# A change to a kernel

A Trainium2 kernel in raw Bass. Each change is traced through the code before it is run; then its result is given, and at the end why.

## The inputs

From the reference program:

~~~python
kernel_name = 'mk_xattn_ffn_d1_seqx_r4_87dd29'
~~~

The reference program's inputs, by name, type and shape:

~~~text
x: float32 [4, 512, 512]
ctx_1024: float32 [4, 512, 256]
L0_xattn_in_proj_w: float32 [512, 256]
L0_xattn_conv_w: float32 [512, 4]
L0_xattn_conv_b: float32 [512]
L0_xattn_x_proj_w: float32 [48, 512]
L0_xattn_dt_proj_w: float32 [512, 16]
L0_xattn_dt_proj_b: float32 [512]
L0_xattn_A_log: float32 [512, 16]
L0_xattn_D: float32 [512]
L0_ffn_w_gate: float32 [2048, 512]
L0_ffn_w_up: float32 [2048, 512]
L0_ffn_w_down: float32 [512, 2048]
L0_ffn_ln_weight: float32 [2048]
~~~

## The kernel

This version passes the check below. Parts that the changes do not touch are left out, as marked.

~~~python
from contextlib import ExitStack
import concourse.bass as bass
from concourse import mybir
F32 = mybir.dt.float32
BF16 = mybir.dt.bfloat16
ALU = mybir.AluOpType
ACT = mybir.ActivationFunctionType
AX = mybir.AxisListType
P = 128
NB, L, E = 4, 512, 512
DM, DS, DR, TAPS = 256, 16, 16, 4
KE = E // P
KL = L // P
KM = DM // P
INNER = 2048
KI = INNER // P
NJ = INNER // 512
TILES = NB * KL
B_AT, C_AT, XD = 32, 48, 64
LN_EPS, Q_EPS, RMS_EPS = 1e-5, 1e-5, 1e-6
EARLY = 3
RING = 4
DIAG = (1, 4, 6, 11, 13, 15)
MAGIC = 1.5 * 2.0 ** 23
WELEMS = float(INNER * E)
class Steps:
    def __init__(self, eng, sem):
        self.eng, self.sem, self.n = eng, sem, 0
    def done(self, ins):
        ins.then_inc(self.sem, 1)
        self.n += 1
    def wait(self):
        self.eng.wait_ge(self.sem, self.n)
def tile(n):
    return 0 <= n < TILES
def mixer_ffn(nc, x, ctx_t, in_t, conv_w, conv_b, xp_t, dt_t, dt_b, a_log, d_skip, w_all, ln_w, out):
    es = ExitStack()
    with es:
        def sb(name, shape, dt=F32):
            return es.enter_context(nc.sbuf_tensor(name, shape, dt))
        def sem(name):
            return es.enter_context(nc.semaphore(name))
        arena = sb("arena", [P, 203 * 256])
        def part(at, kib):
            return arena[:, at * 256:(at + kib) * 256]
# ... lines 46 to 48 left out
        def gate_rows(b):
            return x_all[:, b * KL:(b + 1) * KL, :]
# ... lines 51 to 57 left out
        W_AT = ((128, 136, 144, 152), (64, 72, 80, 88), (96, 104, 96, 104))
        WD_AT = (32, 40, 48, 56)
        def w_full(at):
            return part(at, 8)
        def w_cut(at):
            return part(at, 8).bitcast(BF16).rearrange("p (h a n) -> p h a n", h=2, a=2)[:, :, 0, :]
        def halves(ap):
            return ap.rearrange("p (h n) -> p h n", h=2)
# ... lines 66 to 75 left out
        def wd(c):
            return w_cut(WD_AT[c // 4])[:, c % 4 // 2, c % 2 * 512:c % 2 * 512 + 512]
# ... lines 78 to 114 left out
        ps = es.enter_context(nc.psum_tensor("ps", [P, 8, 512], F32))
        G_BANK, U_BANK, DOWN_BANK = (4, 6, 0), (5, 7, 1), (2, 3)
        ps_q = ps[:, 6:8, :].rearrange("p a n -> p (a n)").bitcast(BF16).rearrange("p (k n) -> p k n", k=KI)
        def ps_end(half):
            return ps[:, half, :].bitcast(BF16).rearrange("p (k n) -> p k n", k=KI // 2)
        c_dram = nc.dram_tensor("c_rows", [NB, DS, L], F32).ap()
        wq_dram = nc.dram_tensor("w_ternary", [8, P, INNER], BF16).ap()
        names = """consts_loaded proj_loaded conv_loaded in_loaded started consts_set act_consts dve_consts
# ... lines 123 to 125 left out
            w_staged wd_scaled wd_cut a_ready dA_ready dB_ready dBu_ready scan_done p_ready p_added y_done y_gated
            lnw_loaded wg_loaded wu_loaded var_ready rstd_ready bias_ready xn_ready s1_ready x_rounded q1_ready p_last
            g_psum u_psum sg_ready h_ready ssq_ready p2_ready aq_ready tq_ready q_ready
            identb_ready qT_psum qT_copied qT_end ssq_end_ready fin_end down_psum down_scaled fin_done dve_steps act_steps pool_steps""".split()
        S = {n: sem(n) for n in names}
# ... lines 131 to 140 left out
        LAST = NB * DS - 1
        ACT_SUMMED, DVE_SUMMED = (4, 5, 5), (0, 3, 7)
        DVE_CUT, ACT_CUT = ((0, 1), (0, 2), (1, 0)), ((0, 0), (0, 3), (1, 1), (1, 2), (1, 3))
        FFN_STEPS = range(TILES)
        END = TILES - 1
        def hold(eng, *waits):
            for name, v in zip(waits[0::2], waits[1::2]):
                if v > 0:
                    eng.wait_ge(S[name] if isinstance(name, str) else name, v)
        UNIT_USERS = (("conv", 0, 0), ("conv", 0, 1), ("conv", 1, 0), ("conv", 1, 1), ("conv", 2, 0), ("conv", 2, 1),
# ... lines 151 to 154 left out
        def two(kind, b, h):
            at = UNIT_USERS.index((kind, b, h)) % 3 * 2
            return ps[:, at:at + 2, :]
        def unit_read(kind, b, h):
            n = b * 2 + h + 1
            return {"conv": ("conv_steps", n * 6), "dt": ("delta_ready", delta_count(b, h)), "z": ("szT_ready", n),
                    "du": ("duT_ready", n)}[kind]
        def delta_count(b, h):
            return b // 2 * 4 + h * 2 + b % 2 + 1
        def is_diag(k):
            return k % DS in DIAG
        def slot(k):
            return len([j for j in range(k) if is_diag(j) == is_diag(k)]) % 2
        def slot_free(k):
            same = [j for j in range(k) if is_diag(j) == is_diag(k)]
            return same[-2] * KE + KE if len(same) > 1 else 0
        def xn(t):
            return xn_early[:, t, :] if t < EARLY else xn_late[:, t % 2, :]
        def q1(t):
            return (q1_early if t < EARLY else q1_late)[:, t % EARLY, :]
        def added(k, half):
            if k % DS == DS - 1 and half == 1:
                return "y_done", (k // DS + 1) * KL
            return "p_added", k * 2 + half + 1 - k // DS
        def flat(ap):
            return ap.rearrange("p k l -> p (k l)")
        block = es.enter_context(nc.Block())
        @block.sync
        def _(sp):
            def load(dst, src, s):
                sp.dma_start(dst, src).then_inc(S[s], 16)
            ctx_v = ctx_t.rearrange("(k p) n -> p k n", p=P)
            x_v = x.rearrange("b (k p) n -> p b k n", p=P)
            def load_x(b):
                sp.dma_start(gate_rows(b), x_v[:, b, :, :]).then_inc(x_loaded[b], 16)
            def load_ctx(b):
                sp.dma_start(ctx[:, :, b * L:b * L + L], ctx_v[:, :, b * L:b * L + L]).then_inc(ctx_loaded[b], 16)
            load_ctx(0)
            load(in_s, in_t.rearrange("(k p) n -> p k n", p=P), "in_loaded")
            load(cw[:], conv_w.rearrange("(k p) n -> p k n", p=P), "conv_loaded")
            with nc.allow_non_contiguous_dma("one column for each channel"):
                load(cb[:], conv_b.rearrange("(k p) -> p k", p=P), "conv_loaded")
            load_x(0)
            def load_weight(w, k):
                sp.dma_start(w_full(W_AT[w][k]), w_all[w * 4 + k, :, :]).then_inc(w_loaded[w][k], 16)
            def store_weight(w, k):
                if (w, k) in ACT_CUT:
                    sp.wait_ge(S["w_staged_act"], ACT_CUT.index((w, k)) + 1)
                else:
                    sp.wait_ge(S["w_staged"], DVE_CUT.index((w, k)) + 1)
                sp.dma_start(halves(wq_dram[w * 4 + k, :, :]), w_cut(W_AT[w][k])).then_inc(wq_stored[w][k], 16)
            def store_c(g):
                sp.wait_ge(S["xdbl_ready"], g + 1)
                for j in range(2):
                    sp.dma_start(c_dram[2 * g + j, :, :], xdbl[j * XD + C_AT:j * XD + XD, g, :]
                                 ).then_inc(S["c_stored"], 16)
            load_weight(0, 0)
            load_ctx(1)
            load_weight(0, 1)
            load_weight(0, 2)
            load_ctx(2)
            load_weight(0, 3)
            load_x(1)
            load_ctx(3)
            load_weight(1, 0)
            load_weight(1, 1)
            load_x(2)
            load_weight(1, 2)
            load_weight(1, 3)
            load_x(3)
            load(a_neg[:], a_log.rearrange("(k p) n -> p k n", p=P), "consts_loaded")
            with nc.allow_non_contiguous_dma("one column for each channel"):
                load(dsk[:], d_skip.rearrange("(k p) -> p k", p=P), "consts_loaded")
            store_weight(0, 0)
            store_weight(0, 1)
            sp.wait_ge(S["in_proj_done"], NB * 2)
            load_weight(2, 0)
            load_weight(2, 1)
            store_weight(0, 2)
            store_c(0)
            store_c(1)
            store_weight(0, 3)
            sp.wait_ge(S["w_summed"], 4)
            load_weight(2, 2)
            store_weight(1, 0)
            sp.wait_ge(S["w_summed"], 5)
            load_weight(2, 3)
            store_weight(1, 1)
            store_weight(1, 2)
            store_weight(1, 3)
            sp.wait_ge(S["c_stored"], 16 * NB)
            def load_c(k):
                s, n = k % 2, k // 2
                hold(sp, "p_ready", k - 1)
                sp.dma_start(c_bc[:, s, :], c_dram[k // DS, k % DS, :].partition_broadcast(P)
                             ).then_inc(c_loaded[s], 16)
            load_c(0)
            load_c(1)
            def load_ternary(dst, w, k, s):
                sp.wait_ge(wq_stored[w][k], 16)
                load(dst[:, k, :], wq_dram[w * 4 + k, :, :], s)
            def load_down(k):
                sp.dma_start(w_full(WD_AT[k]), w_all[8 + k, :, :]).then_inc(wd_loaded[k], 16)
            def turn_q1(t):
                sp.wait_ge(S["q1_ready"], t + 1)
                sp.dma_start(q1T[:, t, :, :], q1(t), transpose=True).then_inc(q1T_done[t], 16)
            def turn_q(t):
                sp.wait_ge(S["q_ready"], t + 1)
                hold(sp, "down_psum", t - 1)
                sp.dma_start(q2T[:, t % 2, :, :], q2[:, t % 2, :], transpose=True).then_inc(qT_done[t % 2], 16)
            out_v = out.rearrange("b (k p) n -> p (b k) n", p=P)
            for b in range(NB):
                for n in range(DS):
                    if b * DS + n > 1:
                        load_c(b * DS + n)
                    if n >= 4 and n % 2 == 0 and n < 12 and b > 0:
                        k = n // 2 - 2
                        sp.wait_ge(S["y_gated"], b * KL)
                        if b == 1:
                            load_ternary(wg, 0, k, "wg_loaded")
                        if b == 2:
                            load_ternary(wu, 1, k, "wu_loaded")
                        if b == 3 and k < 2:
                            load_down(k)
                        if b == 3 and k == 2:
                            load(lnw, ln_w.partition_broadcast(P), "lnw_loaded")
                    if b == 3 and n == 12:
                        hold(sp, *added(b * DS + 8, 0))
                        load_down(3)
                    if b == 3 and n in (9, 13):
                        turn_q1(n // 4 - 2)
            sp.wait_ge(S["dA_ready"], NB * DS * KE)
            load_down(2)
            def store_out(t):
                if t == END:
                    sp.wait_ge(S["fin_end"], 1)
                else:
                    sp.wait_ge(S["fin_done"], t + 1)
                sp.dma_start(out_v[:, t, :], o_s[:, t % 2, :]).then_inc(out_stored[t % 2], 16)
            turn_q1(2)
            for t in range(TILES + 3):
                if tile(t - 3):
                    store_out(t - 3)
                if tile(t - 1) and t - 1 < END - 1:
                    turn_q(t - 1)
                if tile(t + 2) and t + 2 >= EARLY:
                    turn_q1(t + 2)
            for s in range(2):
                sp.wait_ge(out_stored[s], 16 * (TILES // 2))
        @block.gpsimd
        def _(pool):
            own = Steps(pool, S["pool_steps"])
            own.done(nc.gpsimd.memset(ident[:], 0.0))
            own.wait()
            nc.gpsimd.affine_select(out=ident[:], in_=ident[:], compare_op=ALU.not_equal, fill=1.0, base=0,
                                    pattern=[[-1, P]], channel_multiplier=1).then_inc(S["consts_set"], 1)
            nc.gpsimd.memset(mhalf[:], -0.5).then_inc(S["consts_set"], 1)
            own.done(nc.gpsimd.memset(row16[:], 0.0))
            own.wait()
            own.done(nc.gpsimd.affine_select(out=row16[:], in_=row16[:], compare_op=ALU.not_equal, fill=1.0, base=-DR,
                                             pattern=[[0, 1]], channel_multiplier=1))
            own.wait()
            nc.gpsimd.affine_select(out=row16[:], in_=row16[:], compare_op=ALU.not_equal, fill=1.0, base=-XD - DR,
                                    pattern=[[0, 1]], channel_multiplier=1).then_inc(S["consts_set"], 1)
            def load(dst, src, s):
                nc.gpsimd.dma_start(dst, src).then_inc(S[s], 16)
            xp_v = xp_t.rearrange("(k p) n -> p k n", p=P)
            pool.wait_ge(S["started"], 1)
            load(xp_s[:, :, 0:DR], xp_v[:, :, 0:DR], "proj_loaded")
            load(xp_s[:, :, B_AT:XD], xp_v[:, :, DR:DR + 2 * DS], "proj_loaded")
            for at in (0, XD):
                load(dt_s[at:at + DR, :], dt_t, "proj_loaded")
                load(dt_s[at + DR:at + DR + 1, :], dt_b.rearrange("(a n) -> a n", a=1), "proj_loaded")
            def x_power(b):
                pool.wait_ge(S["x_var"], b + 1)
                nc.gpsimd.tensor_tensor(rstd_x[:, b, :], var_x[:, b, :], mhalf[:, 0:KE],
                                        ALU.pow).then_inc(S["x_rstd"], 1)
                pool.wait_ge(S["x_rstd"], b + 1)
            def x_norm(b):
                for k in range(KE):
                    row = x_all[:, b * KE + k, :]
                    nc.gpsimd.tensor_scalar(row, row, mv_x[:, b, k, 0:1], rstd_x[:, b, k:k + 1], ALU.subtract,
                                            ALU.mult).then_inc(S["x_normed"], 1)
            def du(b):
                pool.wait_ge(S["delta_ready"], delta_count(b, 1))
                if b < 2:
                    pool.wait_ge(wq_stored[0][b], 16)
                else:
                    pool.wait_ge(S["duT_psum"], (b - 2) * 2 + 2)
                nc.gpsimd.tensor_tensor(du_s[:, b % 2, :, :], delta_u[:, b, 0, :, :], delta_u[:, b, 1, :, :],
                                        ALU.mult).then_inc(S["du_ready"], 1)
            for b in range(3):
                x_power(b)
                x_norm(b)
            du(0)
            du(1)
            x_power(3)
            x_norm(3)
            du(2)
            du(3)
            pool.wait_ge(S["consts_loaded"], 16 * 2)
            for k in range(KE):
                nc.gpsimd.tensor_scalar(skip[:, k, :], ident[:], dsk[:, k:k + 1], None,
                                        ALU.mult).then_inc(S["skip_ready"], 1)
            def product(k):
                s = k % 2
                pool.wait_ge(c_loaded[s], (k // 2 + 1) * 16)
                pool.wait_ge(S["scan_done"], k * KE + KE)
                nc.gpsimd.tensor_tensor(hs[:, k % RING, :, :], hs[:, k % RING, :, :],
                                        c_bc[:, s:s + 1, :].to_broadcast([P, KE, L]),
                                        ALU.mult).then_inc(S["p_ready"], 1)
            x_v = x.rearrange("b (k p) n -> p b k n", p=P)
            def add_x(b):
                pool.wait_ge(S["y_gated"], (b + 1) * KL)
                nc.gpsimd.dma_start(gate_rows(b), x_v[:, b, :, :], accum_op=ALU.add).then_inc(x1_added[b], 16)
            def power(n, first, last):
                hold(pool, "var_ready", n)
                nc.gpsimd.tensor_tensor(rstd2[:, first:last], var2[:, first:last], mhalf[:, first:last],
                                        ALU.pow).then_inc(S["rstd_ready"], 1)
            for b in range(NB):
                for n in range(DS):
                    if b * DS + n < LAST:
                        product(b * DS + n)
                    if n == 3 and b > 0:
                        add_x(b - 1)
                    if b == NB - 1 and n % 4 == 0 and n // 4 < EARLY:
                        power(n // 4 + 1, 0, 1)
                    if b == NB - 1 and n in (6, 10):
                        t = n // 4 - 1
                        pool.wait_ge(S["x_rounded"], t + 1)
                        nc.gpsimd.tensor_scalar(q1(t), xn(t), MAGIC, 127.0, ALU.subtract,
                                                ALU.min).then_inc(S["q1_ready"], 1)
            add_x(NB - 1)
            def weigh(t, s, half):
                hold(pool, "h_ready", t * 4 + 2 * half + 2, "q_ready", t - 1)
                w = slice(half * 1024, half * 1024 + 1024)
                nc.gpsimd.tensor_tensor(p2[:, s, w], h2[:, s, w], lnw[:, w], ALU.mult).then_inc(S["p2_ready"], 1)
            def weigh_end(j):
                hold(pool, "h_ready", END * 4 + j + 1, "q_ready", END - 1)
                w = slice(j * 512, j * 512 + 512)
                nc.gpsimd.tensor_tensor(p2[:, END % 2, w], h2[:, END % 2, w], lnw[:, w],
                                        ALU.mult).then_inc(S["p2_ready"], 1)
            def add_rows(t):
                pool.wait_ge(S["down_scaled"], t + 1)
                nc.gpsimd.tensor_tensor(o_s[:, t % 2, :], o_s[:, t % 2, :], x_all[:, t, :],
                                        ALU.add).then_inc(S["fin_done"], 1)
            pool.wait_ge(S["lnw_loaded"], 16)
            for t in FFN_STEPS:
                if tile(t - 1) or tile(t + 3):
                    power(EARLY + t + 1, 0 if tile(t + 3) else 1, 2 if tile(t - 1) else 1)
                if t < END:
                    weigh(t, t % 2, 0)
                    weigh(t, t % 2, 1)
                    if tile(t - 2):
                        add_rows(t - 2)
            for j in range(NJ):
                weigh_end(j)
            power(EARLY + END + 2, 1, 2)
            add_rows(END - 2)
            add_rows(END - 1)
        @block.scalar
        def _(act):
            own = Steps(act, S["act_steps"])
            act.wait_ge(S["conv_loaded"], 16 * 2)
            def last_tap(b, h):
                act.wait_ge(S["in_proj_done"], b * 2 + h + 1)
                for j in range(2):
                    k = 2 * h + j
                    nc.scalar.activation(delta_u[:, b, 1, k, :], two("conv", b, h)[:, j, :], ACT.Identity,
                                         bias=cb[:, k:k + 1],
                                         scale=cw[:, k, TAPS - 1:TAPS]).then_inc(S["tap0_done"], 1)
            def silu_u(b):
                act.wait_ge(S["conv_steps"], (b + 1) * 12)
                u = flat(delta_u[:, b, 1])
                nc.scalar.activation(u, u, ACT.Silu).then_inc(S["u_ready"], 1)
            def silu_z(b, h):
                act.wait_ge(S["szT_psum"], b * 2 + 2)
                nc.scalar.activation(gate_rows(b)[:, 2 * h:2 * h + 2, :], two("z", b, h),
                                     ACT.Silu).then_inc(S["szT_ready"], 1)
            def sum_weight(w, k):
                act.wait_ge(w_loaded[w][k], 16)
                own.done(nc.scalar.activation(w_junk, w_full(W_AT[w][k]), ACT.Abs,
                                              accum_out=wstat[:, w * 4 + k:w * 4 + k + 1]))
                own.wait()
                act.sem_inc(S["w_summed_act"], 1)
            def scale_weight(w, k):
                act.wait_ge(S["w_inv_ready"], w + 1)
                nc.scalar.activation(w_full(W_AT[w][k]), w_full(W_AT[w][k]), ACT.Identity, bias=magic[:],
                                     scale=winv[:, w:w + 1]).then_inc(S["w_scaled"], 1)
            def cut_weight(w, k):
                act.wait_ge(S["w_scaled"], w * 4 + k + 1)
                nc.scalar.activation(w_cut(W_AT[w][k]), halves(w_full(W_AT[w][k])), ACT.Sign,
                                     bias=minus_magic[:]).then_inc(S["w_staged_act"], 1)
            def keep_xdbl(g):
                act.wait_ge(S["xdbl_psum"], g + 1)
                nc.scalar.activation(xdbl[:, g, :], ps[:, 6, :], ACT.Identity,
                                     bias=row16[:]).then_inc(S["xdbl_ready"], 1)
            def keep_bT(g):
                act.wait_ge(S["bT_psum"], g + 1)
                nc.scalar.activation(bT[:, 2 * g:2 * g + 2, :, :], ps[:, 7, :].rearrange(
                    "p (k j n) -> p j k n", k=KL, j=2)[:, :, :, B_AT:C_AT], ACT.Copy).then_inc(S["bT_ready"], 1)
            def softplus(b, h):
                act.wait_ge(S["v_psum"], delta_count(b, h))
                nc.scalar.activation(delta_u[:, b, 0, 2 * h:2 * h + 2, :], two("dt", b, h),
                                     ACT.Softplus).then_inc(S["delta_ready"], 1)
            act.preload_act_table_set("silu_and_others")
            last_tap(0, 0)
            sum_weight(0, 0)
            last_tap(0, 1)
            sum_weight(0, 1)
            last_tap(1, 0)
            sum_weight(0, 2)
            last_tap(1, 1)
            sum_weight(0, 3)
            last_tap(2, 0)
            silu_u(0)
            act.wait_ge(S["dve_consts"], 2)
            scale_weight(0, 0)
            silu_u(1)
            last_tap(2, 1)
            last_tap(3, 0)
            cut_weight(0, 0)
            scale_weight(0, 1)
            sum_weight(1, 2)
            scale_weight(0, 2)
            last_tap(3, 1)
            act.wait_ge(S["consts_set"], 3)
            keep_xdbl(0)
            silu_u(2)
            scale_weight(0, 3)
            silu_u(3)
            cut_weight(0, 3)
            act.preload_act_table_set("softplus")
            softplus(0, 0)
            softplus(1, 0)
            keep_xdbl(1)
            softplus(0, 1)
            softplus(1, 1)
            keep_bT(0)
            softplus(2, 0)
            softplus(3, 0)
            softplus(2, 1)
            scale_weight(1, 0)
            softplus(3, 1)
            keep_bT(1)
            act.preload_act_table_set("silu_and_others")
            silu_z(0, 0)
            silu_z(0, 1)
            scale_weight(1, 1)
            scale_weight(1, 2)
            silu_z(1, 0)
            cut_weight(1, 1)
            silu_z(1, 1)
# ... lines 508 to 520 left out
            def norm(t):
                hold(act, "bias_ready", t + 1, "q1_ready", t - 1 if t > EARLY + 1 else 0)
                nc.scalar.activation(xn(t), x_all[:, t, :], ACT.Identity, bias=bia[:],
                                     scale=rstd2[:, 0:1]).then_inc(S["xn_ready"], 1)
            for b in range(NB):
                for n in range(DS):
# ... lines 527 to 538 left out
                    for i in range(KE):
                        hold(act, "scan_done", (k - 2) * KE + i + 1)
                        nc.scalar.activation(dA[:, s, i, :], delta_u[:, b, 0, i, :], ACT.Exp,
                                             scale=a_neg[:, i, n:n + 1]).then_inc(S["dA_ready"], 1)
                    if b == NB - 1 and n >= 4 and n % 4 == 0:
                        norm(n // 4 - 1)
                    if b == NB - 1 and n >= 6 and n % 4 == 2:
                        t = n // 4 - 1
                        act.wait_ge(S["s1_ready"], t + 1)
                        nc.scalar.activation(xn(t), xn(t), ACT.Identity, bias=magic[:],
                                             scale=s1[:]).then_inc(S["x_rounded"], 1)
            act.preload_act_table_set("silu_and_others")
            act.wait_ge(S["w_inv_ready"], 3)
            DOWN_ORDER = (0, 1, 3, 2)
            def scale_down(n):
                k = DOWN_ORDER[n]
                act.wait_ge(wd_loaded[k], 16)
                nc.scalar.activation(w_full(WD_AT[k]), w_full(WD_AT[k]), ACT.Identity, bias=magic[:],
                                     scale=winv[:, 2:3]).then_inc(S["wd_scaled"], 1)
            def cut_down(n):
                k = DOWN_ORDER[n]
                act.wait_ge(S["wd_scaled"], n + 1)
                nc.scalar.activation(w_cut(WD_AT[k]), halves(w_full(WD_AT[k])), ACT.Sign,
                                     bias=minus_magic[:]).then_inc(S["wd_cut"], 1)
            def round_x(t):
                act.wait_ge(S["s1_ready"], t + 1)
                nc.scalar.activation(xn(t), xn(t), ACT.Identity, bias=magic[:], scale=s1[:]).then_inc(S["x_rounded"], 1)
            for n in range(2):
                scale_down(n)
                cut_down(n)
            scale_down(2)
            def scale_rows(t):
                hold(act, "down_psum", t + 1, out_stored[t % 2], t // 2 * 16)
                nc.scalar.activation(o_s[:, t % 2, :], ps[:, DOWN_BANK[t % 2], :], ACT.Copy,
                                     scale=dsc[:, t:t + 1]).then_inc(S["down_scaled"], 1)
            def silu(t, j):
                i = t * 4 + j
                hold(act, "g_psum", i + 1, "h_ready", i - 1)
                nc.scalar.activation(sg[:, j % 2, :], ps[:, G_BANK[i % 3], :], ACT.Silu,
                                     scale=scales[:, t, 0:1]).then_inc(S["sg_ready"], 1)
            for t in FFN_STEPS:
# ... lines 580 to 600 left out
                if tile(t - 1):
                    hold(act, "aq_ready", t)
                    nc.scalar.activation(p2[:, 1 - s, :], p2[:, 1 - s, :], ACT.Identity, bias=magic[:],
                                         scale=aq[:, t - 1:t]).then_inc(S["tq_ready"], 1)
                if tile(t + 2) and t + 2 >= EARLY:
                    round_x(t + 2)
                if tile(t):
# ... lines 608 to 628 left out
        def _(dve):
            own = Steps(dve, S["dve_steps"])
            def step(ins):
                own.done(ins)
                own.wait()
            nc.vector.memset(xp_s, 0.0).then_inc(S["started"], 1)
            step(nc.vector.memset(ones[:], 1.0))
            nc.vector.memset(magic[:], MAGIC).then_inc(S["dve_consts"], 1)
            nc.vector.memset(minus_magic[:], -MAGIC).then_inc(S["dve_consts"], 1)
            def conv(b, h):
                v = delta_u[:, b, 1, :, :]
# ... lines 640 to 651 left out
            def sum_weight(w, k):
                dve.wait_ge(w_loaded[w][k], 16)
                nc.vector.tensor_reduce(out=wstat[:, w * 4 + k:w * 4 + k + 1], in_=w_full(W_AT[w][k]), axis=AX.X,
                                        op=ALU.add, apply_absolute_value=True).then_inc(S["w_summed"], 1)
            def mean_weight(w):
                dve.wait_ge(S["w_total"], w + 1)
                m = wmean[:, w:w + 1]
                nc.vector.tensor_reduce(out=wsum[:, w:w + 1], in_=ps[:, 7, 0:4], axis=AX.X,
                                        op=ALU.add).then_inc(S["w_added"], 1)
                dve.wait_ge(S["w_added"], w + 1)
                nc.vector.tensor_scalar(m, wsum[:, w:w + 1], 1.0 / WELEMS, Q_EPS, ALU.mult,
                                        ALU.max).then_inc(S["w_mean_done"], 1)
                dve.wait_ge(S["w_mean_done"], w + 1)
                nc.vector.reciprocal(winv[:, w:w + 1], m).then_inc(S["w_inv_ready"], 1)
            def cut_weight(w, k):
                dve.wait_ge(S["w_scaled"], w * 4 + k + 1)
                out = w_cut(W_AT[w][k])
                nc.vector.tensor_scalar(out, halves(w_full(W_AT[w][k])), MAGIC, 1.0, ALU.subtract,
                                        ALU.min).then_inc(S["w_cut"], 1)
                dve.wait_ge(S["w_cut"], DVE_CUT.index((w, k)) + 1)
                nc.vector.tensor_scalar(out, out, -1.0, None, ALU.max).then_inc(S["w_staged"], 1)
            def x_stats(b):
                dve.wait_ge(x_loaded[b], 16)
                for k in range(KE):
                    own.done(nc.vector.bn_stats(bst_x[:, k, :], x_all[:, b * KE + k, :]))
                own.wait()
                for k in range(KE):
                    own.done(nc.vector.bn_aggr(mv_x[:, b, k, :], bst_x[:, k, :]))
                own.wait()
                nc.vector.tensor_scalar(var_x[:, b, :], mv_x[:, b, :, 1], LN_EPS, None,
                                        ALU.add).then_inc(S["x_var"], 1)
            def keep_duT(b, h):
                dve.wait_ge(wq_stored[1][b], 16)
                dve.wait_ge(S["duT_psum"], b * 2 + h + 1)
                nc.vector.tensor_copy(turned[:, b, 2 * h:2 * h + 2, :], two("du", b, h)).then_inc(S["duT_ready"], 1)
# ... lines 687 to 708 left out
            keep_duT(0, 0)
            keep_duT(0, 1)
            sum_weight(2, 2)
            sum_weight(2, 3)
            keep_duT(1, 0)
            mean_weight(2)
            keep_duT(1, 1)
            keep_duT(2, 0)
            keep_duT(2, 1)
            keep_duT(3, 0)
            keep_duT(3, 1)
            nc.vector.tensor_copy(identb[:], ident[:]).then_inc(S["identb_ready"], 1)
            dve.wait_ge(S["act_consts"], 1)
            nc.vector.tensor_scalar(a_neg[:], a_neg[:], -1.0, None, ALU.mult).then_inc(S["a_ready"], 1)
            for k in range(4):
                dve.wait_ge(wq_stored[0][k], 16)
            def scan(k):
                for i in range(KE):
                    if k >= RING:
                        hold(dve, *added(k - RING, i // 2))
                    dve.wait_ge(S["dA_ready"], k * KE + i + 1)
                    dve.wait_ge(S["dBu_ready"], k * KE + i + 1)
                    nc.vector.tensor_tensor_scan(out=hs[:, k % RING, i, :], data0=dA[:, k % 2, i, :],
                                                 data1=ps[:, 4 + i, :], initial=0.0, op0=ALU.mult,
                                                 op1=ALU.add).then_inc(S["scan_done"], 1)
                    if k >= DS and k % DS == 2 and i == 1:
                        gate_y(k // DS - 1)
            def gate_y(b):
                for c in range(KL):
                    row = x_all[:, b * KL + c, :]
                    dve.wait_ge(S["y_done"], b * KL + c + 1)
                    nc.vector.tensor_tensor(row, ps[:, c, :], row, ALU.mult).then_inc(S["y_gated"], 1)
            def variance(n, chain):
                if n is not None:
                    dve.wait_ge(x1_added[n // KL], 16)
                    step(nc.vector.bn_stats(bst[:], x_all[:, n, :]))
                    own.done(nc.vector.bn_aggr(mv[:], bst[:]))
                if chain is not None:
                    dve.wait_ge(S["ssq_ready"], chain + 1)
                    own.done(nc.vector.tensor_scalar(var2[:, 1:2], ssq[:, chain:chain + 1], scales[:, chain, 1:2],
                                                     1.0 / INNER, ALU.mult, ALU.mult))
                own.wait()
                if n is not None:
                    own.done(nc.vector.tensor_scalar(var2[:, 0:1], mv[:, 1:2], LN_EPS, None, ALU.add))
                if chain is not None:
                    own.done(nc.vector.tensor_scalar(var2[:, 1:2], var2[:, 1:2], scales[:, chain, 1:2], RMS_EPS,
                                                     ALU.mult, ALU.add))
                own.wait()
                dve.sem_inc(S["var_ready"], 1)
            def bias(n):
                dve.wait_ge(S["rstd_ready"], n)
                nc.vector.tensor_scalar(bia[:], mv[:, 0:1], rstd2[:, 0:1], -1.0, ALU.mult,
                                        ALU.mult).then_inc(S["bias_ready"], 1)
            def scale_hidden(h):
                one = slice(h, h + 1)
                dve.wait_ge(S["rstd_ready"], EARLY + h + 2)
                own.wait()
                own.done(nc.vector.tensor_scalar(crm[:, one], rstd2[:, 1:2], scales[:, h, 1:2], None, ALU.mult))
                if h == END:
                    own.done(nc.vector.tensor_scalar(amax[:, one], half_max[:, 0:1], half_max[:, 1:2],
                                                     half_max[:, 2:3], ALU.max, ALU.max))
                else:
                    own.done(nc.vector.tensor_scalar(amax[:, one], half_max[:, 0:1], half_max[:, 1:2], None, ALU.max))
                own.wait()
                step(nc.vector.tensor_scalar(mx[:, one], amax[:, one], crm[:, one], Q_EPS, ALU.mult, ALU.max))
                step(nc.vector.reciprocal(aq[:, one], mx[:, one]))
                nc.vector.tensor_scalar(aq[:, one], aq[:, one], crm[:, one], 127.0, ALU.mult,
                                        ALU.mult).then_inc(S["aq_ready"], 1)
                own.done(nc.vector.tensor_scalar(dsc[:, one], mx[:, one], 1.0 / 127.0, wmean[:, 2:3], ALU.mult,
                                                 ALU.mult))
            def scale_row(x):
                own.wait()
                dve.wait_ge(S["xn_ready"], x + 1)
                step(nc.vector.tensor_reduce(out=am[:], in_=xn(x), axis=AX.X, op=ALU.max, apply_absolute_value=True))
                step(nc.vector.tensor_scalar(am[:], am[:], Q_EPS, None, ALU.max))
                own.done(nc.vector.reciprocal(s1[:], am[:]))
                for w in range(2):
                    own.done(nc.vector.tensor_scalar(scales[:, x, w:w + 1], wmean[:, w:w + 1], am[:], 1.0 / 127.0,
                                                     ALU.mult, ALU.mult))
                own.wait()
                step(nc.vector.tensor_scalar(s1[:], s1[:], 127.0, None, ALU.mult))
                dve.sem_inc(S["s1_ready"], 1)
            def cut_x(t):
                dve.wait_ge(S["x_rounded"], t + 1)
                if t >= 2 * EARLY:
                    dve.wait_ge(q1T_done[t - EARLY], 16)
                nc.vector.tensor_scalar(q1(t), xn(t), MAGIC, 127.0, ALU.subtract, ALU.min).then_inc(S["q1_ready"], 1)
            def biggest(t, half):
                dve.wait_ge(S["p2_ready"], t * 2 + half + 1)
                own.done(nc.vector.tensor_reduce(
                    out=half_max[:, half:half + 1], in_=p2[:, t % 2, half * 1024:half * 1024 + 1024], axis=AX.X,
                    op=ALU.max, apply_absolute_value=True))
            def biggest_end(part_of, first, last):
                dve.wait_ge(S["p2_ready"], END * 2 + last)
                own.done(nc.vector.tensor_reduce(
                    out=half_max[:, part_of:part_of + 1], in_=p2[:, END % 2, first * 512:last * 512], axis=AX.X,
                    op=ALU.max, apply_absolute_value=True))
            def gated_up(t, j):
                dve.wait_ge(S["sg_ready"], t * 4 + j + 1)
                dve.wait_ge(S["u_psum"], t * 4 + j + 1)
                nc.vector.tensor_tensor(h2[:, t % 2, j * 512:(j + 1) * 512], sg[:, j % 2, :], ps[:, U_BANK[(t * 4 + j) % 3], :],
                                        ALU.mult).then_inc(S["h_ready"], 1)
            for b in range(NB):
                for n in range(DS):
                    scan(b * DS + n)
                    t = n // 4
                    if b == NB - 1 and n % 4 == 0 and t > 0:
                        scale_row(t - 1)
                    if b == NB - 1 and n % 4 == 0 and t < EARLY:
                        variance(t, None)
                    if b == NB - 1 and n % 4 == 2 and t < EARLY:
                        bias(t + 1)
            dve.wait_ge(S["p_ready"], LAST)
            dve.wait_ge(c_loaded[LAST % 2], (LAST // 2 + 1) * 16)
            dve.wait_ge(S["scan_done"], LAST * KE + KE)
            for half in range(2):
                rows = slice(2 * half, 2 * half + 2)
                nc.vector.tensor_tensor(hs[:, LAST % RING, rows, :], hs[:, LAST % RING, rows, :],
                                        c_bc[:, LAST % 2:LAST % 2 + 1, :].to_broadcast([P, 2, L]),
                                        ALU.mult).then_inc(S["p_last"], 1)
            cut_x(2)
            gated_up(0, 0)
            gate_y(NB - 1)
            for t in FFN_STEPS:
                s = t % 2
                if tile(t) and t > 0:
                    gated_up(t, 0)
                if tile(t - 1) or tile(t + 3):
                    variance(t + 3 if tile(t + 3) else None, t - 1 if tile(t - 1) else None)
                if tile(t - 1):
                    biggest(t - 1, 1)
                if tile(t):
                    gated_up(t, 1)
                x_row = t + 2 if tile(t + 2) and t + 2 >= EARLY else None
                if tile(t - 1):
                    scale_hidden(t - 1)
                if x_row is not None:
                    scale_row(x_row)
                if tile(t + 3):
                    bias(EARLY + t + 1)
                if tile(t):
                    gated_up(t, 2)
                if t == END:
                    biggest_end(0, 0, 2)
                if tile(t - 1):
                    dve.wait_ge(S["tq_ready"], t)
                    hold(dve, qT_done[1 - s], (t - 1) // 2 * 16)
                    nc.vector.tensor_scalar(q2[:, 1 - s, :], p2[:, 1 - s, :], MAGIC, 127.0, ALU.subtract,
                                            ALU.min).then_inc(S["q_ready"], 1)
                if x_row is not None:
                    cut_x(x_row)
                gated_up(t, 3)
                if t < END:
                    biggest(t, 0)
            biggest_end(1, 2, 3)
            dve.wait_ge(S["ssq_ready"], END + 1)
            step(nc.vector.tensor_scalar(var_end[:], ssq[:, END:END + 1], scales[:, END, 1:2], 1.0 / INNER, ALU.mult,
                                         ALU.mult))
            own.done(nc.vector.tensor_scalar(var_end[:], var_end[:], scales[:, END, 1:2], RMS_EPS, ALU.mult, ALU.add))
            dve.wait_ge(S["ssq_end_ready"], 1)
            own.done(nc.vector.tensor_scalar(ssq_end[:], ssq_end[:], scales[:, END, 1:2], 1.0 / INNER, ALU.mult,
                                             ALU.mult))
            own.wait()
            step(nc.vector.tensor_scalar(var2[:, 1:2], ssq_end[:], scales[:, END, 1:2], var_end[:], ALU.mult, ALU.add))
            dve.sem_inc(S["var_ready"], 1)
            biggest_end(2, 3, 4)
            scale_hidden(END)
            dve.wait_ge(qT_done[END % 2], END // 2 * 16)
            for half in range(2):
                w = slice(half * 1024, half * 1024 + 1024)
                dve.wait_ge(S["tq_ready"], END + half + 1)
                nc.vector.tensor_scalar(q2[:, END % 2, w], p2[:, END % 2, w], MAGIC, 127.0, ALU.subtract,
                                        ALU.min).then_inc(S["q_ready"], 1)
            dve.wait_ge(S["qT_psum"], 3)
            nc.vector.tensor_copy(q2T[:, END % 2, 8:16, :], ps_end(1)).then_inc(S["qT_end"], 1)
            dve.wait_ge(S["down_psum"], TILES)
            dve.wait_ge(out_stored[END % 2], END // 2 * 16)
            nc.vector.scalar_tensor_tensor(out=o_s[:, END % 2, :], in0=ps[:, DOWN_BANK[END % 2], :],
                                           scalar=dsc[:, END:END + 1], in1=x_all[:, END, :], op0=ALU.mult,
                                           op1=ALU.add).then_inc(S["fin_end"], 1)
        @block.tensor
        def _(pe):
            mm = nc.tensor.matmul
            def take(kind, b, h):
                before = UNIT_USERS.index((kind, b, h)) - 3
                if before >= 0:
                    hold(pe, *unit_read(*UNIT_USERS[before]))
                return two(kind, b, h)
            def conv(b, h):
                pe.wait_ge(ctx_loaded[b], 16)
                to = take("conv", b, h)
                for j in range(2):
                    k = 2 * h + j
                    for c in range(KM):
                        last = mm(to[:, j, :], in_s[:, c, k * P:(k + 1) * P], ctx[:, c, b * L:(b + 1) * L],
                                  start=(c == 0), stop=(c == KM - 1))
                last.then_inc(S["in_proj_done"], 1)
            def project(g):
                pe.wait_ge(S["u_ready"], 2 * g + 2)
                hold(pe, "xdbl_ready", g)
                for k in range(KE):
                    for j in range(2):
                        last = mm(ps[j * XD:j * XD + XD, 6, :], xp_s[:, k, :], delta_u[:, 2 * g + j, 1, k, :],
                                  start=(k == 0), stop=(k == KE - 1))
                last.then_inc(S["xdbl_psum"], 1)
            def turn_xdbl(g):
                pe.wait_ge(S["xdbl_ready"], g + 1)
                for c in range(KL):
                    last = nc.tensor.transpose(ps[:, 7, c * P:(c + 1) * P], xdbl[:, g, c * P:(c + 1) * P], ident[:])
                last.then_inc(S["bT_psum"], 1)
            def delta_in(b, h):
                pe.wait_ge(S["xdbl_ready"], b // 2 + 1)
                to = take("dt", b, h)
                rows = slice(b % 2 * XD, b % 2 * XD + DR + 1)
                for i in range(2):
                    k = 2 * h + i
                    last = mm(to[:, i, :], dt_s[rows, k * P:(k + 1) * P], xdbl[rows, b // 2, :], start=True, stop=True)
                last.then_inc(S["v_psum"], 1)
            def turn_z(b, h):
                pe.wait_ge(S["x_normed"], b * KE + KE)
                to = take("z", b, h)
                for j in range(2):
                    c = 2 * h + j
                    for k in range(KE):
                        last = nc.tensor.transpose(to[:, j, k * P:(k + 1) * P],
                                                   x_all[:, b * KE + k, c * P:(c + 1) * P], ident[:])
                last.then_inc(S["szT_psum"], 1)
            def turn_du(b, h):
                pe.wait_ge(S["du_ready"], b + 1)
                to = take("du", b, h)
                for j in range(2):
                    c = 2 * h + j
                    for k in range(KE):
                        last = nc.tensor.transpose(to[:, j, k * P:(k + 1) * P],
                                                   du_s[:, b % 2, k, c * P:(c + 1) * P], ident[:])
                last.then_inc(S["duT_psum"], 1)
            def total(w):
                hold(pe, "w_summed_act", ACT_SUMMED[w], "w_summed", DVE_SUMMED[w])
                mm(ps[:, 7, 0:4], ones[:], wstat[:, w * 4:w * 4 + 4], start=True, stop=True).then_inc(S["w_total"], 1)
            pe.wait_ge(S["in_loaded"], 16)
            conv(0, 0)
# ... lines 950 to 997 left out
            def turn(k, i):
                pe.wait_ge(S["dB_ready"], k * KL + KL)
                hold(pe, "scan_done", (k - 1) * KE + i + 1)
                for c in range(KL):
                    to = ps[:, 4 + i, c * P:(c + 1) * P]
                    if is_diag(k):
                        last = mm(to, turned[:, k // DS, c, i * P:(i + 1) * P], dgB[:, slot(k), c, :], start=True,
                                  stop=True)
                    else:
                        last = nc.tensor.transpose(to, dB[:, slot(k), c, i * P:(i + 1) * P], ident[:])
                last.then_inc(S["dBu_ready"], 1)
            def add(k, i):
# ... lines 1010 to 1014 left out
                for c in range(KL):
                    if n == 0 and i == 0:
                        hold(pe, "y_gated", (b - 1) * KL + c + 1)
                    last = mm(ps[:, c, i * P:(i + 1) * P], hs[:, k % RING, i, c * P:(c + 1) * P], ident[:],
                              start=(n == 0 and i == 0), stop=(n == DS - 1), is_transpose=True,
                              skip_group_check=True)
                    if n == DS - 1 and i == KE - 1:
                        last.then_inc(S["y_done"], 1)
                    elif c == KL - 1 and i % 2 == 1:
                        last.then_inc(S["p_added"], 1)
            def add_skip(b, i, c):
                if b == 0 and c == 0:
                    pe.wait_ge(S["skip_ready"], i + 1)
                mm(ps[:, c, i * P:(i + 1) * P], delta_u[:, b, 1, i, c * P:(c + 1) * P], skip[:, i, :], start=False,
                   stop=False, skip_group_check=True)
# ... lines 1030 to 1040 left out
            def gate_and_up(t, j):
                i = t * 4 + j
                if j == 0:
                    pe.wait_ge(q1T_done[t], 16)
                hold(pe, "h_ready", i - 2)
                for bank, w, done in ((G_BANK[i % 3], wg, "g_psum"), (U_BANK[i % 3], wu, "u_psum")):
                    for c in range(KE):
                        last = mm(ps[:, bank, :], q1T[:, t, c, :], w[:, c, j * 512:(j + 1) * 512],
                                  start=(c == 0), stop=(c == KE - 1))
                    last.then_inc(S[done], 1)
            def down(t, first, end):
                hold(pe, "down_scaled", t - 1)
                for c in range(first, end):
                    last = mm(ps[:, DOWN_BANK[t % 2], :], q2T[:, t % 2, c, :], wd(c), start=(c == 0), stop=(c == KI - 1))
                if end == KI:
                    last.then_inc(S["down_psum"], 1)
# ... lines 1057 to 1064 left out
            for t in FFN_STEPS:
                for j in range(NJ):
                    if tile(t) and t * 4 + j > 1:
                        gate_and_up(t, j)
                    if j == 2 and tile(t - 2):
                        pe.wait_ge(qT_done[t % 2], ((t - 2) // 2 + 1) * 16)
                        pe.wait_ge(S["wd_cut"], 4)
                        down(t - 2, 0, KI)
            def turn_end(t, to, first):
                for c in range(to.shape[1]):
                    last = nc.tensor.transpose(to[:, c, :], q2[:, t % 2, (first + c) * P:(first + c + 1) * P], identb[:])
                last.then_inc(S["qT_psum"], 1)
# ... lines 1077 to 1092 left out
def kernel(**inputs):
# ... lines 1094 to 1115 left out
    args = [nc.dram_tensor(k, v.shape, mybir.dt.from_np(v.dtype), kind="ExternalInput").ap() for k, v in arrays.items()]
    out = nc.dram_tensor("out", (NB, L, E), F32, kind="ExternalOutput").ap()
# ... lines 1118 to 1120 left out
~~~

## The check

Each version is built for the chip and then run in the instruction-level simulator with its race detector on. The run must end, and the outputs must be finite and agree with the reference within bounds. A version can fail by a data race, a semaphore race, a deadlock, NaN or inf, wrong values, a read of memory that it has not written, or a refusal by the build. The simulator fills memory that was never written with NaN and refuses most reads of bytes that still belong to an earlier tile.

## Change 1, to the kernel above

~~~diff
--- before.py
+++ after.py
@@ -281,8 +281,8 @@
                     if b == 3 and n == 12:
                         hold(sp, *added(b * DS + 8, 0))
                         load_down(3)
-                    if b == 3 and n in (9, 13):
-                        turn_q1(n // 4 - 2)
+                    if b == 3 and n == 9:
+                        turn_q1(0)
             sp.wait_ge(S["dA_ready"], NB * DS * KE)
             load_down(2)
             def store_out(t):
@@ -291,6 +291,7 @@
                 else:
                     sp.wait_ge(S["fin_done"], t + 1)
                 sp.dma_start(out_v[:, t, :], o_s[:, t % 2, :]).then_inc(out_stored[t % 2], 16)
+            turn_q1(1)
             turn_q1(2)
             for t in range(TILES + 3):
                 if tile(t - 3):
@@ -375,16 +376,16 @@
                 for n in range(DS):
                     if b * DS + n < LAST:
                         product(b * DS + n)
-                    if n == 3 and b > 0:
-                        add_x(b - 1)
+                    if n == 3 and b == 1:
+                        add_x(0)
                     if b == NB - 1 and n % 4 == 0 and n // 4 < EARLY:
                         power(n // 4 + 1, 0, 1)
-                    if b == NB - 1 and n in (6, 10):
-                        t = n // 4 - 1
-                        pool.wait_ge(S["x_rounded"], t + 1)
-                        nc.gpsimd.tensor_scalar(q1(t), xn(t), MAGIC, 127.0, ALU.subtract,
+                    if b == NB - 1 and n == 6:
+                        pool.wait_ge(S["x_rounded"], 1)
+                        nc.gpsimd.tensor_scalar(q1(0), xn(0), MAGIC, 127.0, ALU.subtract,
                                                 ALU.min).then_inc(S["q1_ready"], 1)
-            add_x(NB - 1)
+            for b in range(1, NB):
+                add_x(b)
             def weigh(t, s, half):
                 hold(pool, "h_ready", t * 4 + 2 * half + 2, "q_ready", t - 1)
                 w = slice(half * 1024, half * 1024 + 1024)
@@ -826,6 +827,7 @@
                 nc.vector.tensor_tensor(hs[:, LAST % RING, rows, :], hs[:, LAST % RING, rows, :],
                                         c_bc[:, LAST % 2:LAST % 2 + 1, :].to_broadcast([P, 2, L]),
                                         ALU.mult).then_inc(S["p_last"], 1)
+            cut_x(1)
             cut_x(2)
             gated_up(0, 0)
             gate_y(NB - 1)
~~~

### Trace

1. The diff, hunk by hunk.
   - SP loop: `turn_q1(1)` leaves b=3, n=13. Only `turn_q1(0)` at n=9 remains.
   - SP tail: `turn_q1(1)` is placed after `load_down(2)` and before `turn_q1(2)`. It touches q1T[:,1], `q1_ready`, `q1T_done[1]`.
   - Pool: `add_x(1)` and `add_x(2)` leave n=3 of blocks 2 and 3 and run after the block loop, before `add_x(3)`. They touch x_all rows 4..11, `y_gated`, `x1_added[1..2]`.
   - Pool: the q1(1) cut at n=10 is removed, with its wait `x_rounded >= 2`.
   - DVE: `cut_x(1)` is added between the p_last products and `cut_x(2)`. It reads xn(1), writes q1(1), increments `q1_ready`.

2. The moved SP transpose. `turn_q1(1)` waits `q1_ready >= 2`. The trips on SP are now turn_q1(0) at n=9, load_c for n=10..15, load_down(3) at n=12, the wait `dA_ready >= 256`, load_down(2), turn_q1(1), turn_q1(2). Who needs q1T row 1? `gate_and_up(t, j)` with j=0 waits `q1T_done[t]`, so t=1 waits `q1T_done[1] >= 16`. gate_and_up(0, j) waits only `q1T_done[0]`, still supplied at n=9. The later transpose delays its reader but does not leave it unguarded. The two transposes are both on the SP stream, so the cross-stream corruption that the Trainium skill's DMA page describes does not arise.

3. Does `q1_ready` still count rows unambiguously? Old increments: Pool, Pool, DVE. New: Pool for row 0, DVE for row 1, DVE for row 2. turn_q1(0) waits 1. Could DVE's increment for row 1 meet that wait before Pool's row 0? DVE first runs `dve.wait_ge(S["p_ready"], LAST)`, that is 63. Pool's 63rd product is product(62), at b=3, n=14, behind the row-0 cut at n=6 in Pool's FIFO.

4. Step 3 leans on Pool order, and the Trainium skill's GPSIMD page warns that consecutive Pool instructions are no barrier between cores. Each instruction, however, completes only when all eight cores have finished, and each core takes instructions in order. A core cannot signal product(62) before finishing its share of the cut, so the completion of product(62) follows the completion of the cut. Increment 1 is therefore before DVE's increments. The wait for 2 can be met only by Pool 1 plus DVE's cut_x(1), and 3 adds cut_x(2) on the same strict FIFO engine. No wait has two possible suppliers.

5. Data of `cut_x(1)`. It waits `x_rounded >= 2`. ACT issues increments for rows 0, 1, 2 at n=6, 10, 14, so 2 covers row 1, whose in-place write to xn(1) is ACT's. `t >= 2 * EARLY` is 1 >= 6, false, and no earlier transpose read that q1 slot: q1(1) is q1_early[:,1,:], first written here. xn(1) is xn_early[:,1,:], separate from rows 0 and 2, and rows from 3 on use xn_late. The tensor_scalar with MAGIC, subtract, 127.0, min is the same expression Pool used, so the values match. Operands are those of cut_x(2) with another index, in the same SBUF tensors; q1_early's placement is in the left-out lines, so any arena overlap of that slot cannot be checked directly.

6. Deadlock around `cut_x(1)`. ACT's x_rounded at n=10 needs `s1_ready >= 2`, from DVE scale_row(1) at b=3, n=8. That needs xn_ready 2 from norm(1) at ACT n=8, bias_ready 2 from DVE n=6, rstd_ready 2 from Pool n=4, and var_ready 2 from DVE variance(1) at n=4. All precede the end of the DVE loop. ACT does not wait on `q1_ready` for rows 0..4: the hold in norm is 0 unless t > 4. At t=5 it wants 4, which DVE supplies with cut_x(3) in FFN trip 1. No cycle appears.

7. The removed Pool waits. Did `x_rounded >= 2` protect s1, rstd2 or bia? s1 is rewritten by scale_row(2) at n=12 after xn_ready 3; ACT's norm(2) at n=12 follows its read of s1 at n=10 in a strict FIFO. rstd2[0:1] is rewritten by power(3) at Pool n=8 after var_ready 3, which comes from variance(2), issued after scale_row(1) has waited for xn_ready 2. The next is power(4) in FFN trip 0, behind var_ready 4, after scale_row(2) waited xn_ready 3. None of these used the deleted wait.

8. The moved accumulating DMAs. `add_x(b)` waits `y_gated >= (b+1)*KL`: 8 for b=1, 12 for b=2, 16 for b=3. These increments come from DVE gate_y(b) at scans 34, 50 and after gated_up(0,0). The DMA into rows 4..7 begins after the gating writes have landed. Destinations of the three are disjoint 4-row groups with separate semaphores, so the skill's warning about two accumulates over the same bytes is not met.

9. Readers of the accumulated rows. variance(n) waits `x1_added[n // KL]`. In block 3 rows 0..2 use index 0, still added at b=1, n=3. FFN t=0 has row 3, index 0. t=1 has row 4, the first use of index 1; t=5 has row 8, index 2; t=12 has row 15, index 3. add_rows and norm reach x_all through later semaphores of that row's chain. A Pool add before t=1 is certain: add_x(1) follows product(62).

10. Can Pool stick at add_x(3), making power(4) late for DVE? gate_y(3) follows gated_up(0,0), which needs g_psum and u_psum of unit 0, hence q1T_done[0], supplied early, and lnw, wg and wu loads that SP issued earlier without the moved adds. y_done 16 needs PE with p_last, incremented before cut_x(1). Power(4) is asked only after gate_y(3) in DVE order. The interior of PE's `add` is left out; nothing printed ties it to x1_added or q1T_done[1].

11. What about the SP order `load_down(2)` before `q1_ready >= 2`? It writes part(48, 8). Formerly row 1's wait preceded this load, but row 2's did not: cut_x(2) already runs with no order against it. So q1_early and xn_early as wholes cannot lie there in a clean version, although the placement lines are left out. Block 3's Pool n=3 wait for y_gated 12 also went; the row-0 cut at n=6 still follows it through scale_row(0), issued on DVE after gate_y(2), then s1_ready and x_rounded. SP waits y_gated 12 itself before its loads.

12. Weighing. No counter is left short, each increment has one possible place in its order, and added work uses legal operands. The riskiest new access is the DVE write of q1(1) with its shared `q1_ready`; `dve.wait_ge(S["p_ready"], LAST)` closes its order against Pool, and `dve.wait_ge(S["x_rounded"], t + 1)` closes its input. The late adds are closed by `dve.wait_ge(x1_added[n // KL], 16)`. The residual doubt is the unseen arena layout. A pass is forecast.

Verdict before the run: it passes the check (chance of passing: 90 in 100).

### Result

The version passed the check. It also gave the right result on a Trainium2 chip.

## Why change 1 passed

A near version deadlocked:

~~~text
DeadlockException: Deadlock detected!
simulate(): machine quiescent with 37 timeline(s) still parked — deadlock:
  core 0 I-1600: parked on SemWait { wait: SyncWait { sync_type: semaphore, id: 145, ant_name: Some("scan_done"), wait_mode: sem_ge_imm, wait_value: Some(197), wait_reg: None }, receive_overhead_ns: 8 }
  core 0 I-228: parked on SemWait { wait: SyncWait { sync_type: semaphore, id: 146, ant_name: Some("p_ready"), wait_mode: sem_ge_imm, wait_value: Some(50), wait_reg: None }, receive_overhead_ns: 0 }
[cut]
~~~

From that version to this one:

~~~diff
--- before.py
+++ after.py
@@ -377,5 +377,5 @@
                     if b * DS + n < LAST:
                         product(b * DS + n)
-                    if n == 3 and b == NB - 1:
+                    if n == 3 and b == 1:
                         add_x(0)
                     if b == NB - 1 and n % 4 == 0 and n // 4 < EARLY:
~~~

The place most easily broken is where the first accumulate sits in Pool's queue. DVE, after `scan(48)` at b=3, n=0, calls `variance(0, None)`, which stops at `dve.wait_ge(x1_added[n // KL], 16)` for index 0. Here `if n == 3 and b == 1:` puts `add_x(0)` after product(19). That product needs `scan_done` 80, and the add needs `y_gated` 4 from `gate_y(0)` inside scan(18). Neither depends on scan 48 or later, so the add can be issued.

The near version placed it at `b == NB - 1`, behind product(51), which needs `scan_done` 208. DVE would stop in `variance(0, None)` after scan(48), with `scan_done` at 196. Pool, with `p_ready` at 49 after product(48), would stop at `power(1, 0, 1)`, whose `hold(pool, "var_ready", n)` wants the increment that the same `variance` call gives. Product(49), which needs 200, and product(51) lie behind that. The two printed waits fit: 197 is the first scan of k=49, and 50 is the value `load_c(51)` holds for. The DVE and Pool waits themselves are not in the printed part, so that pair is derived from the code.

`add_x(1)` to `add_x(3)` may come late because row 4, the first to use index 1, is asked for only in FFN trip 1, after all products. The deciding rule, in-order issue with no wait on something queued behind one's own dependents, comes from the code and fits the message. The chip run was also right.

The trace in hindsight. The forecast was right. Step 9 decided it: "rows 0..2 use index 0, still added at b=1, n=3", with index 1 first needed at FFN t=1. It did not spell out the cycle that a later `add_x(0)` would make, and step 12 ranked the q1(1) write above it. Step 10 is false in one item: gated_up(0,0) needs "lnw, wg and wu loads". `gate_and_up` reads wg and wu; lnw is read only by Pool's `weigh` and `weigh_end`. Step 11 rested on left-out placement lines, and its inference about q1_early and xn_early "as wholes" does not locate row 1's slot. Steps 5 and 10 also met left-out lines. The simulator pass settles the doubt over the layout and PE's `add` for that check; the chip result was right as well.

To carry over. When an operation is moved later in one engine's queue, find the first wait on its semaphore and check that nothing now queued ahead of it needs work that the waiting engine issues after that wait.
